# Relational GCN block and residual graph attention block over sorted edges

A Trainium2 kernel in Tile, and a series of changes to it. Each change is traced through the code, then its result is given.

The kernel packs 100000 edges and 6250 self edges into F32-ordered keys, sorts them on DVE with transposes on PE, and cuts them into 832 tiles of 128 edges. `Weave.run` interleaves the tracing of four generators: the first normalisation, the relation weights, the sort and the first message table. Each message layer then gathers table rows by indirect DMA on Pool, multiplies them by selection matrices built on Activation, and adds the PSUM windows into `acc` on DVE; the attention layers add a segmented softmax by scans, carried over 26 chunks. Tile supplies the semaphores and gives tiles their slots by tag, and a slot returns when every accessor of its tile is done. At the end `in_order` chains the instructions of DVE, Activation, PE and Pool in traced order, while SP stays free.

## The inputs

The reference program's inputs, by name, type and shape:

~~~text
x: float32 [6250, 128]
src: int32 [100000]
dst: int32 [100000]
edge_type_16: int32 [100000]
L0_gnn_basis1: float32 [8, 128, 128]
L0_gnn_w_comp1: float32 [16, 8]
L0_gnn_loop_w1: float32 [128, 128]
L0_gnn_bias1: float32 [128]
L0_gnn_basis2: float32 [8, 128, 128]
L0_gnn_w_comp2: float32 [16, 8]
L0_gnn_loop_w2: float32 [128, 128]
L0_gnn_bias2: float32 [128]
L1_gnn_W1: float32 [128, 128]
L1_gnn_a1_src: float32 [4, 32]
L1_gnn_a1_dst: float32 [4, 32]
L1_gnn_b1: float32 [128]
L1_gnn_g1: float32 [128]
L1_gnn_beta1: float32 [128]
L1_gnn_W2: float32 [128, 128]
L1_gnn_a2_src: float32 [4, 32]
L1_gnn_a2_dst: float32 [4, 32]
L1_gnn_b2: float32 [128]
L1_gnn_g2: float32 [128]
L1_gnn_beta2: float32 [128]
~~~

## The kernel

This version passes the check below.

~~~python
from contextlib import ExitStack
import concourse.bass as bass
import concourse.tile as tile
from concourse import mybir
from concourse.masks import make_identity
from concourse._compat import with_exitstack
F32 = mybir.dt.float32
I32 = mybir.dt.int32
BF16 = mybir.dt.bfloat16
AF = mybir.ActivationFunctionType
ALU = mybir.AluOpType
AX = mybir.AxisListType
DVE = mybir.EngineType.DVE
P = 128
N = 6250
E = 100000
D = 128
NB = 49
LAST = N - (NB - 1) * P
R = 17
NBASE = 8
H = 4
FH = D // H
DG = D + 2 * H
SW = 1024
SC = SW // P
NT = 832
TC = 32
NCH = NT // TC
NP = NT // SC
G = 16
GD = 8
AW = 6400
EPS = 1e-5
BIG = 1e30
KOFF = 32
KDST = 18
KREL = 13
PAD = (N + KOFF) << KDST
class Weave:
    def __init__(self):
        self.clock, self.now = {}, 0.0
    def run(self, *streams):
        todo = [[s, next(s), 0.0] for s in streams]
        while todo:
            def start(t):
                engine, cost, *after = t[1]
                return max([self.clock.get(engine, 0.0), t[2]] + [f() for f in after])
            t = min(todo, key=start)
            engine, cost = t[1][:2]
            self.now = self.clock[engine] = t[2] = start(t) + cost
            t[1] = next(t[0], None)
            if t[1] is None:
                todo.remove(t)
def column(t):
    return (t % SC) * NP + t // SC
class Gnn:
    def __init__(self, ctx, tc, a, out):
        self.tc, self.nc, self.a, self.out = tc, tc.nc, a, out
        pool = lambda name, bufs, **kw: ctx.enter_context(tc.tile_pool(name=name, bufs=bufs, **kw))
        self.const = pool("const", 1)
        self.small = pool("small", 2)
        self.dram = pool("dram", 1, space=bass.MemoryType.DRAM)
        self.psum = pool("psum", 8, space=bass.MemoryType.PSUM)
        self.pool = pool
    def in_order(self):
        last = {}
        for i in self.nc.cur_bb.bb.instructions:
            e = i.engine
            if e not in (DVE, mybir.EngineType.Activation, mybir.EngineType.PE, mybir.EngineType.Pool):
                continue
            if e in last:
                self.tc.add_manual_dep(i, last[e].name, mybir.DependencyInfo(
                    mybir.DependencyClass.NoSync, mybir.DependencyReason.DATA), reason="traced order")
            last[e] = i
    def ps(self):
        return self.psum.tile([P, 512], F32, name="ps")
    def flip(self, x, k, bit):
        if k == 0 or k == 16:
            low = 1 << bit(1 if k == 0 else 16)
            v = x.rearrange("p (h y l) -> p h y l", y=2, l=low)
            self.nc.vector.tensor_scalar_mul(v[:, :, 1, :], v[:, :, 1, :], -1.0)
            return
        lo, hi = sorted((bit(k), bit(k + 1)))
        if hi == lo + 1:
            v = x.rearrange("p (h y z l) -> p h y z l", y=2, z=2, l=1 << lo)
            for y in range(2):
                self.nc.vector.tensor_scalar_mul(v[:, :, y, 1 - y, :], v[:, :, y, 1 - y, :], -1.0)
        else:
            assert lo == 0 and (2 << hi) == SW
            v = x.rearrange("p (y m z) -> p y m z", y=2, z=2)
            for y in range(2):
                self.nc.vector.tensor_scalar_mul(v[:, y, :, 1 - y], v[:, y, :, 1 - y], -1.0)
    def exchange(self, pool, x, b):
        y = pool.tile([P, SW], F32, name="stage", bufs=4)
        xv = x.rearrange("p (h j l) -> p h j l", j=2, l=1 << b)
        yv = y.rearrange("p (h j l) -> p h j l", j=2, l=1 << b)
        self.nc.vector.tensor_tensor(yv[:, :, 0, :], xv[:, :, 0, :], xv[:, :, 1, :], ALU.min)
        self.nc.vector.tensor_tensor(yv[:, :, 1, :], xv[:, :, 0, :], xv[:, :, 1, :], ALU.max)
        return y
    def turn(self, pool, x):
        nc = self.nc
        y = pool.tile([P, SW], F32, name="stage", bufs=4)
        yield "PE", 2.0
        ps = [self.ps(), self.ps()]
        for b in range(SC):
            nc.tensor.transpose(ps[b // 4][:, b % 4 * P:(b % 4 + 1) * P], x[:, b * P:(b + 1) * P], self.ident)
        yield "DVE", 0.8
        nc.vector.tensor_copy(y[:, :512], ps[0])
        nc.scalar.copy(y[:, 512:], ps[1])
        self.turned = y
    def sort(self, pool, x):
        straight = lambda i: i
        turned = lambda i: i if i < 10 else i - 10
        for level in range(1, 18):
            top = level - 1
            if level >= 10:
                yield from self.turn(pool, x)
                x = self.turned
            yield "DVE", 0.5
            self.flip(x, level - 1, straight if level < 10 else turned)
            while level >= 10 and top >= 7:
                yield "DVE", 1.33
                x = self.exchange(pool, x, turned(top))
                top -= 1
            if level >= 10:
                yield from self.turn(pool, x)
                x = self.turned
            while top >= 0:
                yield "DVE", 1.33
                x = self.exchange(pool, x, top)
                top -= 1
        self.srt = x
    EP, EW = 125, E // 125
    def load_graph(self):
        nc, ld, sp = self.nc, {}, self.edges
        for q, name in ((nc.sync, "dst"), (nc.scalar, "edge_type_16"), (nc.sync, "src")):
            t = ld[name] = sp.tile([self.EP, self.EW], I32, name=name)
            q.dma_start(t, self.a[name].rearrange("(p f) -> p f", f=self.EW))
        n = N // self.EP
        self.key = sp.tile([P, SW], I32, name="key")
        nc.gpsimd.iota(self.key, pattern=[[0, SW]], base=PAD, channel_multiplier=0)
        self.self_d = sp.tile([self.EP, n], I32, name="self_d")
        nc.gpsimd.iota(self.self_d, pattern=[[1, n]], base=KOFF, channel_multiplier=n)
        self.self_s = sp.tile([self.EP, n], I32, name="self_s")
        nc.gpsimd.iota(self.self_s, pattern=[[1, n]], base=0, channel_multiplier=n)
        self.ld = ld
    def graph(self):
        nc, const, sp = self.nc, self.const, self.edges
        EP, EW, key = self.EP, self.EW, self.key
        self.keys = self.dram.tile([P * SW], I32, name="keys")
        dofs, rs, rl = self.ld["dst"], self.ld["src"], self.ld["edge_type_16"]
        yield "DVE", 3.5, lambda: 13.0
        nc.vector.tensor_scalar_add(dofs, dofs, float(KOFF))
        nc.vector.tensor_scalar_add(rl, rl, 1.0)
        nc.vector.scalar_tensor_tensor(rs, rl, KREL, rs, op0=ALU.logical_shift_left, op1=ALU.bitwise_or)
        nc.vector.scalar_tensor_tensor(key[:EP, :EW], dofs, KDST, rs,
                                       op0=ALU.logical_shift_left, op1=ALU.bitwise_or)
        nc.vector.scalar_tensor_tensor(key[:EP, EW:EW + N // EP], self.self_d, KDST, self.self_s,
                                       op0=ALU.logical_shift_left, op1=ALU.bitwise_or)
        yield from self.sort(sp, key.bitcast(F32))
        nc.sync.dma_start(self.keys.rearrange("(p f) -> p f", f=SW), self.srt.bitcast(I32))
        yield from self.turn(sp, self.srt)
        yield "DVE", 2.3
        turned = self.turned.bitcast(I32).rearrange("e (c p) -> e c p", p=P)[:, :, :NP]
        cols = lambda t: t.rearrange("e (c p) -> e c p", p=NP)
        self.src_i = const.tile([P, NT], I32, name="src_i")
        nc.vector.tensor_scalar(cols(self.src_i), turned, (1 << KREL) - 1, None, op0=ALU.bitwise_and)
        rel = sp.tile([P, SW], I32, name="stage", bufs=4)[:, :NT]
        nc.vector.tensor_scalar(cols(rel), turned, KREL, 31, op0=ALU.logical_shift_right, op1=ALU.bitwise_and)
        self.row_i = const.tile([P, NT], I32, name="row_i")
        nc.vector.scalar_tensor_tensor(self.row_i, self.src_i, float(R), rel, op0=ALU.mult, op1=ALU.add)
        dst_i = sp.tile([P, SW], I32, name="stage", bufs=4)[:, :NT]
        nc.vector.tensor_scalar(cols(dst_i), turned, KDST, None, op0=ALU.logical_shift_right)
        self.dst = sp.tile([P, NT], F32, name="dstf")
        nc.vector.tensor_scalar(self.dst, dst_i, -float(KOFF), float(N), op0=ALU.add, op1=ALU.min)
    order = staticmethod(lambda v: v.rearrange("o (c p) -> o p c", p=NP))
    by_tile = staticmethod(lambda v: v.rearrange("o (p c) -> o p c", c=SC))
    def windows(self):
        nc, const, dst = self.nc, self.const, self.dst
        order, by_tile = self.order, self.by_tile
        self.base = const.tile([1, NT], I32, name="base")
        nc.vector.tensor_copy(by_tile(self.base), order(dst[0:1, :]))
        self.behind = const.tile([P, NT], F32, name="behind")
        scratch = self.acc[0:1, 1, :]
        last, firsts, lasts = scratch[:, :NT], scratch[:, NT:2 * NT], scratch[:, 2 * NT:3 * NT + 1]
        flags = scratch[:, 4 * NT:6 * NT].rearrange("o (i t) -> o i t", i=2)
        for c in range(0, NT, NT // 2):
            w = slice(c, c + NT // 2)
            ps = self.ps()[:, :NT // 2]
            nc.tensor.matmul(ps, self.ones, dst[0:1, w], start=True, stop=True)
            nc.vector.tensor_sub(self.behind[:, w], ps, dst[:, w])
            ps = self.ps()[:, :NT // 2]
            nc.tensor.matmul(ps[:1, :], self.ident[:, P - 1:P], dst[:, w], start=True, stop=True)
            nc.vector.tensor_copy(last[:, w], ps[:1, :])
        nc.vector.tensor_copy(by_tile(firsts), order(dst[0:1, :]))
        nc.vector.memset(lasts[:, 0:1], -1.0)
        nc.vector.tensor_copy(by_tile(lasts[:, 1:]), order(last))
        nc.vector.tensor_tensor(flags[:, 0, :], firsts, lasts[:, :NT], ALU.is_equal)
        nc.vector.tensor_tensor(flags[:, 1, :], firsts, lasts[:, 1:], ALU.is_equal)
        self.both = const.tile([H, 2, NT], BF16, name="both")
        for i in range(2):
            for c in range(0, NT, NT // 2):
                w = slice(c, c + NT // 2)
                ps = self.ps()[:, :NT // 2]
                nc.tensor.matmul(ps[:H, :], self.ones[:, :H], flags[:, i, w], start=True, stop=True)
                nc.vector.tensor_copy(self.both[:, i, w], ps[:H, :])
    def chains(self, pool, scratch):
        nc, const = self.nc, self.const
        chunked = lambda t: t.rearrange("h (k t) -> h k t", t=TC)
        link, one = chunked(self.both[:, 0, :]), chunked(self.both[:, 1, :])
        self.link = link
        wide = [H, NCH, TC + 1]
        self.linkpen = const.tile(wide, BF16, name="linkpen")
        nc.vector.memset(self.linkpen, -BIG)
        lk = pool.tile([H, NCH, TC], F32, name="lk", bufs=1)
        nc.vector.tensor_scalar(lk, link, 1.0, BIG, op0=ALU.subtract, op1=ALU.mult)
        nc.vector.tensor_copy(self.linkpen[:, :, :TC], lk)
        yield
        self.through = const.tile(wide, BF16, name="through")
        nc.vector.memset(self.through, 0.0)
        nc.vector.tensor_mul(self.through[:, :, 1:], link, one)
        self.throughpen = const.tile(wide, BF16, name="throughpen")
        nc.vector.tensor_scalar(self.throughpen, self.through, 1.0, BIG, op0=ALU.subtract, op1=ALU.mult)
        yield
        self.backpen = const.tile(wide, BF16, name="backpen")
        nc.vector.memset(self.backpen, -BIG)
        nc.vector.tensor_scalar(self.backpen[:, :, :TC], one, 1.0, BIG, op0=ALU.subtract, op1=ALU.mult)
        nc.vector.tensor_add(self.backpen[:, :, :TC - 1], self.backpen[:, :, :TC - 1], self.linkpen[:, :, 1:TC])
        yield
        self.rows = const.tile([P, NCH, P], F32, name="rows")
        ri = scratch.bitcast(I32).rearrange("p (k e) -> p k e", e=P)
        kv = self.keys[:NT * P].rearrange("(k t e) -> t k e", t=TC, e=P)
        for h in range(H):
            nc.sync.dma_start(ri[h * TC:(h + 1) * TC], kv)
        for k in range(0, NCH, 2):
            yield
            nc.vector.tensor_scalar(ri[:, k:k + 2], ri[:, k:k + 2], KDST, None, op0=ALU.logical_shift_right)
            nc.vector.tensor_scalar_mul(self.rows[:, k:k + 2], ri[:, k:k + 2], BIG)
        self.rowlink = const.tile([P, NCH], F32, name="rowlink")
        for k in range(NCH):
            yield
            self.spread(self.rowlink[:, k:k + 1], lk[:, k, :])
    def gathered(self, out, cols):
        nc = self.nc
        m = len(cols)
        t = self.small.tile([P, m, TC], F32, name=f"sel{m}")
        for i, c in enumerate(cols):
            nc.vector.tensor_scalar(t[:, i, :], self.tile_of, c, None, op0=ALU.mult)
        nc.tensor.matmul(out, self.head_of, t.rearrange("p m t -> p (m t)"), start=True, stop=True)
    def own_tile(self, out, v):
        nc = self.nc
        t = self.small.tile([P, TC], F32, name="spread")
        nc.vector.tensor_mul(t, v, self.tile_of)
        nc.vector.tensor_reduce(out, t, AX.X, ALU.add)
    def spread(self, out, v):
        ps = self.ps()
        self.nc.tensor.matmul(ps[:, :TC], self.of_head, v, start=True, stop=True)
        self.own_tile(out, ps[:, :TC])
    def rsqrt(self, v):
        nc, small = self.nc, self.small
        shape = list(v.shape)
        t = [small.tile(shape, F32, name=f"rs{i}_{shape[1]}") for i in range(4)]
        nc.vector.tensor_scalar_add(t[0], v, EPS)
        nc.scalar.activation(t[1], t[0], AF.Sqrt)
        nc.vector.reciprocal(t[2], t[1])
        nc.vector.tensor_mul(t[3], t[2], t[2])
        nc.vector.tensor_mul(t[3], t[3], t[0])
        nc.vector.tensor_scalar(t[3], t[3], -0.5, 1.5, op0=ALU.mult, op1=ALU.add)
        nc.vector.tensor_mul(t[2], t[2], t[3])
        return t[2]
    def load_x(self, x, b0, nb):
        nc = self.nc
        full = nb if b0 + nb < NB else nb - 1
        r0, r1 = b0 * P, (b0 + full) * P
        nc.sync.dma_start(x[:, :full, :], self.a["x"][r0:r1, :].rearrange("(b p) d -> p b d", p=P))
        if full < nb:
            nc.vector.memset(x[:, full, :], 0.0)
            nc.sync.dma_start(x[:LAST, full, :], self.a["x"][r1:, :])
    def norm_stats(self, pool, x, nb):
        nc, tile = self.nc, lambda name: pool.tile([P, nb], F32, name=name)
        st = pool.tile([P, nb, nc.vector.BN_STATS_DIM], F32, name="ln_st")
        for b in range(nb):
            nc.vector.bn_stats(st[:, b, :], x[:, b, :])
        v = lambda i: st[:, :, i]
        m, d, q = tile("ln_m"), tile("ln_d"), tile("ln_q")
        nc.vector.tensor_sub(d, v(1), v(4))
        nc.vector.scalar_tensor_tensor(d, d, D / 4, d, op0=ALU.mult, op1=ALU.mult)
        nc.vector.tensor_add(q, v(2), v(5))
        nc.vector.tensor_add(m, v(1), v(4))
        nc.vector.tensor_add(q, q, d)
        nc.vector.tensor_scalar(q, q, 1.0 / D, EPS, op0=ALU.mult, op1=ALU.add)
        root = tile("ln_root")
        nc.scalar.activation(root, q, AF.Sqrt)
        return m, q, root
    def norm_factors(self, pool, stats):
        nc, (m, q, root) = self.nc, stats
        nb = m.shape[1]
        tile = lambda name: pool.tile([P, nb], F32, name=name)
        r, u, o = tile("ln_r"), tile("ln_u"), tile("ln_o")
        nc.vector.reciprocal(r, root)
        nc.vector.tensor_mul(u, r, r)
        nc.vector.tensor_mul(u, u, q)
        nc.vector.tensor_scalar(u, u, -0.5, 1.5, op0=ALU.mult, op1=ALU.add)
        nc.vector.tensor_mul(r, r, u)
        nc.vector.scalar_tensor_tensor(o, m, -0.5, r, op0=ALU.mult, op1=ALU.mult)
        return r, o
    def norm_apply(self, y, x, factors, nb):
        r, o = factors
        for b in range(nb):
            self.nc.scalar.activation(y[:, b, :], x[:, b, :], AF.Relu, scale=r[:, b:b + 1], bias=o[:, b:b + 1])
    def to_features(self, hT, y, b0, nb, copy):
        nc = self.nc
        for c0 in range(0, nb, 4):
            n = min(4, nb - c0)
            ps = self.ps()
            for b in range(n):
                nc.tensor.transpose(ps[:, b * P:(b + 1) * P], y[:, c0 + b, :], self.ident)
            copy(hT[:, (b0 + c0) * P:(b0 + c0 + n) * P], ps[:, :n * P])
    def first_norm(self, pool, hT, done):
        nc, loaded = self.nc, []
        def load(j):
            if j < 7:
                loaded.append(pool.tile([P, 7, D], F32, name="xs", bufs=3))
                self.load_x(loaded[j], j * 7, 7)
        for j in range(3):
            load(j)
        for j, b0 in enumerate(range(0, NB, 7)):
            xs = loaded[j]
            yield "DVE", 3.4, lambda t=19.0 + 5 * j: t
            stats = self.norm_stats(pool, xs, 7)
            yield "DVE", 1.1
            factors = self.norm_factors(pool, stats)
            y = pool.tile([P, 7, D], F32, name="y")
            self.norm_apply(y, xs, factors, 7)
            load(j + 3)
            yield "PE", 1.8, lambda t=self.weave.now + 2.0: t
            self.to_features(hT, y, b0, 7, nc.scalar.copy)
            done[j] = self.weave.now + 1.2
        yield "none", 0.0
    def gather(self, out, table, idx):
        self.nc.gpsimd.indirect_dma_start(
            out=out, out_offset=None, in_=table,
            in_offset=bass.IndirectOffsetOnAxis(ap=idx, axis=0))
    def bases(self, t0, n):
        _, v = self.nc.values_load_multi_w_load_instructions(
            self.base[0:1, t0:t0 + n], engines=[DVE], min_val=0, max_val=N,
            skip_runtime_bounds_check_because="nodes are at most N after the minimum with N")
        return v
    def selections(self, t0):
        nc = self.nc
        s = self.sel.tile([P, GD, P], F32, name="sel")
        for i in range(GD):
            c = column(t0 + i)
            nc.scalar.activation(s[:, i, :], self.window, AF.Abs, bias=self.behind[:, c:c + 1])
        nc.scalar.activation(s, s, AF.Relu, scale=-1.0, bias=1.0)
        return s
    def rgcn_weights(self, parts, basis, w_comp, loop_w, bias):
        nc, w = self.nc, self.weights
        bs = w.tile([P, NBASE, D], F32, name="basis")
        nc.scalar.dma_start(bs, basis.rearrange("b i o -> i b o"))
        wc = w.tile([P, R - 1, NBASE], F32, name="wc")
        nc.scalar.dma_start(wc.rearrange("p r b -> p (r b)"), w_comp.rearrange("r b -> (r b)").partition_broadcast(P))
        self.rbias = w.tile([P, 1], F32, name="rbias", bufs=2)
        with nc.allow_non_contiguous_dma(reason="one value per partition"):
            nc.scalar.dma_start(self.rbias, bias.rearrange("(p o) -> p o", o=1))
        wr = self.wr = w.tile([P, R, D], F32, name="wr")
        nc.scalar.dma_start(wr[:, 0, :], loop_w)
        for b in range(NBASE):
            yield "ACT", 4.5, lambda: 20.0
            part = wr[:, 1:, :] if b == 0 else parts()
            for r in range(R - 1):
                nc.scalar.activation(part[:, r, :], bs[:, b, :], AF.Copy, scale=wc[:, r, b:b + 1])
            for r in range(0, R - 1, 4) if b else ():
                if r % 8 == 0:
                    yield "DVE", 1.3
                nc.vector.tensor_add(wr[:, 1 + r:5 + r, :], wr[:, 1 + r:5 + r, :], part[:, r:r + 4, :])
        yield "none", 0.0
    def rgcn_table(self, hT, copies, done=None, wdone=None):
        nc = self.nc
        wf = self.wr.rearrange("p r o -> p (r o)")
        RD = R * D
        self.table = self.dram.tile([N * R, D], F32, name="rtable", bufs=2)
        tv = self.table.rearrange("(n r) o -> n (r o)", r=R)
        for b in range(NB):
            rows = P if b < NB - 1 else LAST
            tb = self.grp.tile([P, RD], F32, name="tb", tag="grp")
            for i, c in enumerate(range(0, RD, 512)):
                n = min(512, RD - c)
                yield "PE", 1.05 if n == 512 else 0.3, lambda: max(done[b // 7], wdone()) if done else 0.0
                ps = self.ps()
                nc.tensor.matmul(ps[:rows, :n], hT[:, b * P:b * P + rows], wf[:, c:c + n], start=True, stop=True)
                copies[i % len(copies)](tb[:rows, c:c + n], ps[:rows, :n])
            nc.sync.dma_start(tv[b * P:b * P + rows, :], tb[:rows, :])
        yield "none", 0.0
    def rgcn(self, acc, others=iter(())):
        nc, table = self.nc, self.table
        s = self.selections(0)
        for t0 in range(0, NT, G):
            v = self.grp.tile([P, G, D], F32, name="v", tag="grp")
            for i in range(G):
                c = column(t0 + i)
                self.gather(v[:, i, :], table, self.row_i[:, c:c + 1])
            at = self.bases(t0, G)
            for i in range(0, G, 4):
                if i % GD == 0:
                    now = s
                ps = self.ps()
                w = lambda j: ps[:, (j % 4) * P:(j % 4 + 1) * P]
                for j in range(i, i + 4):
                    nc.tensor.matmul(w(j), v[:, j, :], now[:, j % GD, :], start=True, stop=True)
                if i % GD == 0 and t0 + i + GD < NT:
                    s = self.selections(t0 + i + GD)
                for j in range(i, i + 4):
                    o = acc[:, bass.ds(at[j], P)]
                    nc.vector.tensor_add(o, o, w(j))
                next(others, None)
        for _ in others:
            pass
    def gat_weights(self, w, a_src, a_dst, b, gamma, beta):
        nc = self.nc
        wa = self.weights.tile([P, DG], F32, name="wa")
        nc.scalar.dma_start(wa[:, :D], w)
        for i, av in enumerate((a_src, a_dst)):
            ab = self.small.tile([P, D], F32, name="ab")
            nc.scalar.dma_start(ab, av.rearrange("h f -> (h f)").partition_broadcast(P))
            nc.vector.tensor_mul(ab, ab, wa[:, :D])
            nc.vector.tensor_reduce(wa[:, D + i * H:D + (i + 1) * H], ab.rearrange("p (h f) -> p h f", h=H),
                                    AX.X, ALU.add)
        cols = self.weights.tile([P, 3], F32, name="gcols", bufs=2)
        with nc.allow_non_contiguous_dma(reason="one value per partition"):
            for i, v in enumerate((b, gamma, beta)):
                nc.scalar.dma_start(cols[:, i:i + 1], v.rearrange("(p o) -> p o", o=1))
        return wa, cols
    def softmax(self, k):
        nc, t = self.nc, lambda name: self.soft.tile([P, P], F32, name=name)
        v, carry = self.v[k], self.carry
        dr = self.rows[:, k, :]
        cut = self.soft.tile([P, P + 1], F32, name="cut")
        nc.vector.tensor_copy(cut[:, 0:1], self.rowlink[:, k:k + 1])
        nc.vector.memset(cut[:, P:], 0.0)
        nc.vector.tensor_sub(cut[:, 1:P], dr[:, :P - 1], dr[:, 1:])
        same = t("same")
        nc.vector.tensor_scalar(same, cut[:, :P], 0.0, None, op0=ALU.is_equal)
        yield
        pens = t("pen0"), t("pen1")
        nc.vector.tensor_scalar(pens[0], dr, dr[:, 0:1], -1.0, op0=ALU.subtract, op1=ALU.mult)
        nc.vector.tensor_scalar(pens[1], dr, dr[:, P - 1:P], None, op0=ALU.subtract)
        yield
        ps = self.ps()
        for i in range(2):
            st = self.soft.tile([P, H, TC], F32, name=f"sd{i}")
            for z in range(2):
                nc.scalar.copy(st[:, :, z * G:(z + 1) * G],
                               v[z][:, :, D + i * H:D + (i + 1) * H].rearrange("p t h -> p h t"))
            nc.tensor.transpose(ps[:, i * P:(i + 1) * P], st.rearrange("p h t -> p (h t)"), self.ident)
        sT, dT = ps[:, :P], ps[:, P:2 * P]
        yield
        own = t("own")
        nc.vector.scalar_tensor_tensor(own, cut[:, :P], 0.0, dT, op0=ALU.is_lt, op1=ALU.mult)
        d = t("d")
        nc.vector.tensor_tensor_scan(d, same, own, 0.0, op0=ALU.mult, op1=ALU.add)
        cps = self.ps()
        self.gathered(cps[:H, :TC], [d[:, P - 1:P]])
        yield
        dl = self.chain.tile([H, TC + 1], F32, name="dl")
        nc.vector.tensor_copy(dl[:, 1:], cps[:H, :TC])
        nc.vector.tensor_copy(dl[:, 0:1], carry[0])
        dc = self.chain.tile([H, TC + 1], F32, name="dc")
        nc.vector.tensor_tensor_scan(dc, self.through[:, k, :], dl, 0.0, op0=ALU.mult, op1=ALU.add)
        df = self.chain.tile([H, TC], F32, name="df")
        nc.vector.tensor_mul(df, dc[:, :TC], self.link[:, k, :])
        ps = self.ps()
        nc.tensor.matmul(ps[:, :TC], self.of_head, df, start=True, stop=True)
        yield
        dcol = self.chain.tile([P, 1], F32, name="dcol")
        self.own_tile(dcol, ps[:, :TC])
        e = t("e")
        nc.vector.tensor_scalar(e, dr, dr[:, 0:1], dcol, op0=ALU.is_equal, op1=ALU.mult)
        nc.vector.tensor_add(e, e, d)
        nc.vector.tensor_add(e, e, sT)
        nc.vector.scalar_tensor_tensor(e, e, 0.2, e, op0=ALU.mult, op1=ALU.max)
        fwd, m = t("own"), t("m")
        nc.vector.tensor_tensor_scan(fwd, cut[:, :P], e, -BIG, op0=ALU.add, op1=ALU.max)
        nc.vector.tensor_tensor_scan(m[:, ::-1], cut[:, P:0:-1], fwd[:, ::-1], -BIG, op0=ALU.add, op1=ALU.max)
        cps = self.ps()
        self.gathered(cps[:H, :2 * TC], [m[:, 0:1], m[:, P - 1:P]])
        yield
        ml = self.chain.tile([H, 2, TC + 1], F32, name="ml")
        nc.vector.tensor_copy(ml[:, 0, :TC], cps[:H, :TC])
        nc.vector.memset(ml[:, 0, TC:], -BIG)
        nc.vector.tensor_copy(ml[:, 1, 1:], cps[:H, TC:2 * TC])
        nc.vector.tensor_copy(ml[:, 1, 0:1], carry[1])
        mc = self.chain.tile([H, 2, TC + 1], F32, name="mc")
        nc.vector.tensor_tensor_scan(mc[:, 0, ::-1], self.backpen[:, k, ::-1], ml[:, 0, ::-1], -BIG,
                                     op0=ALU.add, op1=ALU.max)
        nc.vector.tensor_tensor_scan(mc[:, 1, :], self.throughpen[:, k, :], ml[:, 1, :], -BIG,
                                     op0=ALU.add, op1=ALU.max)
        fb = self.chain.tile([H, 2, TC], F32, name="fb")
        nc.vector.tensor_add(fb[:, 0, :], mc[:, 1, :TC], self.linkpen[:, k, :TC])
        nc.vector.tensor_add(fb[:, 1, :TC - 1], mc[:, 0, 1:TC], self.linkpen[:, k, 1:TC])
        nc.vector.memset(fb[:, 1, TC - 1:], -BIG)
        ps = self.ps()
        nc.tensor.matmul(ps[:, :2 * TC], self.of_head, fb.rearrange("h i t -> h (i t)"), start=True, stop=True)
        sh = self.chain.tile([H, 1], F32, name="sh")
        nc.vector.tensor_sub(sh, carry[1], mc[:, 0, 0:1])
        nc.vector.tensor_scalar_min(sh, sh, 0.0)
        nc.scalar.activation(sh, sh, AF.Exp)
        nc.tensor.matmul(ps[:, 2 * TC:2 * TC + 1], self.of_head, sh, start=True, stop=True)
        yield
        cols = self.chain.tile([P, 2], F32, name="mcol")
        for i in range(2):
            self.own_tile(cols[:, i:i + 1], ps[:, i * TC:(i + 1) * TC])
        for i in range(2):
            nc.vector.scalar_tensor_tensor(m, pens[i], cols[:, i:i + 1], m, op0=ALU.add, op1=ALU.max)
        nc.vector.tensor_sub(e, e, m)
        self.shrink = self.chain.tile([P, 1], F32, name="shrink")
        nc.vector.tensor_copy(self.shrink, ps[:, 2 * TC:2 * TC + 1])
        nc.scalar.activation(e, e, AF.Exp)
        ps = self.ps()
        nc.tensor.transpose(ps[:, :P], e, self.ident)
        yield
        w = self.soft.tile([P, H, TC], F32, name="w")
        nc.scalar.copy(w.rearrange("p h t -> p (h t)"), ps[:, :P])
        self.w, self.carry = w, (dc[:, TC:], mc[:, 1, TC:])
    def sums(self, k, w, shrink):
        nc, v, Q = self.nc, self.v[k], 4
        def weight(t):
            x = v[t // G][:, t % G:t % G + Q, :D].rearrange("p t (h f) -> p t h f", h=H)
            wz = w[:, :, t:t + Q].rearrange("p h t -> p t h")
            nc.vector.tensor_mul(x, x, wz[:, :, :, None].to_broadcast([P, Q, H, FH]))
        def spread(t):
            we = self.wide.tile([P, GD, D], F32, name="we")
            nc.scalar.copy(we.rearrange("p t (h f) -> p t h f", h=H),
                           w[:, :, t:t + GD].rearrange("p h t -> p t h")[:, :, :, None].to_broadcast([P, GD, H, FH]))
            return we
        def add(t, at, ps):
            for j in range(2):
                o = self.acc[:, :, bass.ds(at[(t + j) % G], P)]
                nc.vector.tensor_add(o, o, ps[:, j * 2 * P:(j + 1) * 2 * P].rearrange("p (i w) -> p i w", i=2))
        we = spread(0)
        weight(0)
        late = None
        for t in range(0, TC, 2):
            if t % G == 0:
                at = self.bases(k * TC + t, G)
                if t == 0:
                    o = self.acc[:, :, bass.ds(at[0], 1)]
                    nc.vector.tensor_scalar(o, o, shrink, None, op0=ALU.mult)
            if t % GD == 0:
                s, e = self.s, we
            ps = self.ps()
            for j in range(2):
                x = ps[:, j * 2 * P:(j + 1) * 2 * P]
                i = t + j
                nc.tensor.matmul(x[:, :P], v[i // G][:, i % G, :D], s[:, i % GD, :], start=True, stop=True)
                nc.tensor.matmul(x[:, P:], e[:, i % GD, :], s[:, i % GD, :], start=True, stop=True)
            if t % GD == 0:
                if k * TC + t + GD < NT:
                    self.s = self.selections(k * TC + t + GD)
                if t + GD < TC:
                    we = spread(t + GD)
            if t % Q == 0 and t + Q < TC:
                weight(t + Q)
            if late:
                add(*late)
            late = (t, at, ps)
            if t % G == G - 2:
                add(*late)
                late = None
            yield
    def gat_table(self, hT, wa, table, b0, n):
        nc = self.nc
        tb = self.grp.tile([P, 10, DG], F32, name="gtb", tag="grp")
        for i in range(n):
            b = b0 + i
            rows = P if b < NB - 1 else LAST
            ps = self.ps()
            nc.tensor.matmul(ps[:rows, :DG], hT[:, b * P:b * P + rows], wa, start=True, stop=True)
            (nc.scalar.copy, nc.vector.tensor_copy)[i % 2](tb[:rows, i, :], ps[:rows, :DG])
        full = n if b0 + n < NB else n - 1
        r0 = b0 * P
        nc.sync.dma_start(table[r0:r0 + full * P, :].rearrange("(b p) d -> p b d", p=P), tb[:, :full, :])
        if full < n:
            nc.sync.dma_start(table[r0 + full * P:N, :], tb[:LAST, full, :])
    def gat(self, table, others=iter(())):
        nc = self.nc
        first = self.chain.tile([H, 2], F32, name="first")
        nc.vector.memset(first[:, 0:1], 0.0)
        nc.vector.memset(first[:, 1:2], -BIG)
        self.carry = (first[:, 0:1], first[:, 1:2])
        self.v = {}
        def gathers(k):
            self.v[k] = [self.grp.tile([P, G, DG], F32, name="v", tag="grp") for z in range(2)]
            for i in range(TC):
                c = column(k * TC + i)
                self.gather(self.v[k][i // G][:, i % G, :], table, self.src_i[:, c:c + 1])
        self.s = self.selections(0)
        gathers(0)
        for _ in self.softmax(0):
            pass
        for k in range(NCH):
            more = k + 1 < NCH
            if more:
                gathers(k + 1)
            adding = self.sums(k, self.w, self.shrink)
            soft = self.softmax(k + 1) if more else iter(())
            for step in range(TC // 2):
                next(adding)
                if step in (2, 4) or step >= TC // 4 - 1:
                    next(soft, None)
                next(others, None)
            for _ in adding:
                pass
            for _ in soft:
                pass
        for _ in others:
            pass
    PIECES = [(b, min(10, NB - b)) for b in range(0, NB, 10)]
    def bn_elu(self, cols, then):
        nc, small = self.nc, self.small
        num, den = self.acc[:, 0, :], self.acc[:, 1, :]
        pieces = [slice(b * P, min((b + n) * P, N)) for b, n in self.PIECES]
        rec = []
        for c in pieces:
            r = self.grp.tile([P, 10 * P], F32, name="rec", tag="grp")[:, :c.stop - c.start]
            nc.scalar.activation(r, den[:, c], AF.Ln)
            rec.append(r)
        for r in rec:
            nc.scalar.activation(r, r, AF.Exp, scale=-1.0)
        n = sum(-(-(c.stop - c.start) // 320) for c in pieces)
        st = small.tile([P, n, nc.vector.BN_STATS_DIM], F32, name="bn_st")
        i = 0
        for c, r in zip(pieces, rec):
            nc.vector.tensor_mul(den[:, c], den[:, c], r)
            nc.vector.scalar_tensor_tensor(num[:, c], den[:, c], 2.0, num[:, c], op0=ALU.subtract, op1=ALU.mult)
            nc.vector.tensor_mul(num[:, c], num[:, c], r)
            nc.scalar.activation(num[:, c], num[:, c], AF.Identity, scale=-1.0, bias=cols[:, 0:1])
        for c in pieces:
            for o in range(c.start, c.stop, 320):
                nc.vector.bn_stats(st[:, i, :], num[:, o:min(o + 320, c.stop)])
                i += 1
        mv = small.tile([P, nc.vector.BN_AGGR_DIM], F32, name="bn_mv")
        nc.vector.bn_aggr(mv, st)
        scale = small.tile([P, 1], F32, name="bn_scale")
        nc.vector.tensor_mul(scale, self.rsqrt(mv[:, 1:2]), cols[:, 1:2])
        beta = cols[:, 2:3]
        for (b0, nb), c in zip(self.PIECES, pieces):
            y, ex = num[:, c], den[:, c]
            nc.vector.tensor_scalar(y, y, mv[:, 0:1], scale, op0=ALU.subtract, op1=ALU.mult)
            nc.scalar.activation(ex, y, AF.Exp, bias=beta)
            nc.vector.tensor_scalar(y, y, beta, None, op0=ALU.add)
            nc.vector.tensor_scalar(ex, ex, 1.0, -1.0, op0=ALU.min, op1=ALU.add)
            nc.vector.tensor_max(y, y, ex)
            then(b0, nb)
    def run(self):
        nc, a, const = self.nc, self.a, self.const
        self.ident = const.tile([P, P], F32, name="ident")
        make_identity(nc, self.ident)
        self.window = const.tile([P, P], F32, name="window")
        nc.gpsimd.iota(self.window, pattern=[[1, P]], base=0, channel_multiplier=0,
                       allow_small_or_imprecise_dtypes=True)
        self.head_of = const.tile([P, H], F32, name="head_of")
        nc.vector.tensor_reduce(self.head_of, self.ident.rearrange("p (h t) -> p h t", t=TC), AX.X, ALU.add)
        self.tile_of = const.tile([P, TC], F32, name="tile_of")
        nc.vector.tensor_reduce(self.tile_of, self.ident.rearrange("p (h t) -> p t h", t=TC), AX.X, ALU.add)
        self.of_head = const.tile([H, P], F32, name="of_head")
        nc.vector.tensor_copy(self.of_head.rearrange("p (h t) -> p h t", t=TC),
                              self.ident[:H, :H, None].to_broadcast([H, H, TC]))
        self.ones = const.tile([1, P], F32, name="ones")
        nc.vector.memset(self.ones, 1.0)
        self.zero = const.tile([P, 1], F32, name="zero")
        nc.vector.memset(self.zero, 0.0)
        self.acc = const.tile([P, 2, AW], F32, name="acc")
        self.weights = self.pool("weights", 1)
        self.grp = self.pool("grp", 5)
        rel = lambda i: [a[f"L0_gnn_{k}{i}"] for k in ("basis", "w_comp", "loop_w", "bias")]
        att = lambda i: [a[f"L1_gnn_{k}"] for k in (f"W{i}", f"a{i}_src", f"a{i}_dst", f"b{i}", f"g{i}", f"beta{i}")]
        one, two = self.acc[:, 0, :], self.acc[:, 1, :]
        clear = lambda t: nc.scalar.copy(t, self.zero.to_broadcast([P, AW]))
        with self.tc.tile_pool(name="edges", bufs=1) as self.edges:
            self.load_graph()
            with self.tc.tile_pool(name="norm1", bufs=2) as pool:
                self.weave = Weave()
                late = float("inf")
                done, wdone = [late] * 7, [late]
                n = [0]
                def parts():
                    n[0] ^= 1
                    return two[:, n[0] * 2048:(n[0] + 1) * 2048].rearrange("p (r o) -> p r o", o=D)
                weights = self.rgcn_weights(parts, *rel(1))
                def weigh():
                    yield from weights
                    wdone[0] = self.weave.now
                    yield "none", 0.0
                def table():
                    yield "none", 0.0, lambda: wdone[0]
                    yield from self.rgcn_table(one, [nc.scalar.copy], done, lambda: wdone[0])
                self.weave.run(self.first_norm(pool, one, done), weigh(), self.graph(), table())
            self.windows()
            clear(two)
        self.sel = self.pool("sel", 3)
        self.x = self.pool("nodes", 1).tile([P, NB, D], F32, name="x")
        self.load_x(self.x, 0, NB)
        with self.tc.tile_pool(name="early", bufs=2) as pool:
            def early():
                for _ in self.rgcn_weights(lambda: pool.tile([P, R - 1, D], F32, name="wpart"), *rel(2)):
                    yield
                yield from self.chains(pool, one[:, :NCH * P])
                clear(one)
            bias = self.rbias
            self.rgcn(two, early())
        for b0, n in self.PIECES:
            c = slice(b0 * P, min((b0 + n) * P, N))
            nc.scalar.activation(two[:, c], two[:, c], AF.Relu, bias=bias)
        for _ in self.rgcn_table(two, [nc.vector.tensor_copy, nc.scalar.copy]):
            pass
        self.rgcn(one)
        bias = self.rbias
        wa, gcols = self.gat_weights(*att(1))
        table = self.dram.tile([N, DG], F32, name="gtable", bufs=2)
        with self.tc.tile_pool(name="norm2", bufs=2) as pool:
            def residual(b0):
                c = slice(b0 * P, min((b0 + 7) * P, N))
                nc.scalar.activation(one[:, c], one[:, c], AF.Relu, bias=bias)
                for c0 in range(b0, b0 + 7, 4):
                    n = min(4, b0 + 7 - c0)
                    ps = self.ps()
                    for b in range(n):
                        nc.tensor.transpose(ps[:, b * P:(b + 1) * P], one[:, (c0 + b) * P:(c0 + b + 1) * P], self.ident)
                    xv = self.x[:, c0:c0 + n, :]
                    nc.vector.tensor_add(xv, xv, ps[:, :n * P].rearrange("p (b d) -> p b d", d=D))
                return self.norm_stats(pool, self.x[:, b0:b0 + 7, :], 7)
            stats = residual(0)
            for b0 in range(0, NB, 7):
                nxt = residual(b0 + 7) if b0 + 7 < NB else None
                y = pool.tile([P, 7, D], F32, name="y")
                self.norm_apply(y, self.x[:, b0:b0 + 7, :], self.norm_factors(pool, stats), 7)
                self.to_features(two, y, b0, 7, nc.scalar.copy)
                self.gat_table(two, wa, table, b0, 7)
                stats = nxt
        self.soft = self.pool("soft", 2)
        self.chain = self.pool("chain", 3)
        self.wide = self.pool("wide", 2)
        clear(one)
        clear(two)
        self.gat(table)
        wa, gcols2 = self.gat_weights(*att(2))
        table = self.dram.tile([N, DG], F32, name="gtable", bufs=2)
        self.bn_elu(gcols, lambda b0, n: self.gat_table(one, wa, table, b0, n))
        clear(two)
        clear(one)
        self.gat(table)
        def finish(b0, n):
            o = self.grp.tile([P, 10, D], F32, name="o", tag="grp")
            for c0 in range(b0, b0 + n, 4):
                m = min(4, b0 + n - c0)
                ps = self.ps()
                for b in range(c0, c0 + m):
                    rows = P if b < NB - 1 else LAST
                    nc.tensor.transpose(ps[:rows, (b - c0) * P:(b - c0 + 1) * P], one[:, b * P:b * P + rows], self.ident)
                full = m if c0 + m < NB else m - 1
                i = c0 - b0
                if full:
                    nc.vector.tensor_add(o[:, i:i + full, :], self.x[:, c0:c0 + full, :],
                                         ps[:, :full * P].rearrange("p (b d) -> p b d", d=D))
                if full < m:
                    nc.vector.tensor_add(o[:LAST, i + full, :], self.x[:LAST, c0 + full, :],
                                         ps[:LAST, full * P:(full + 1) * P])
            full = n if b0 + n < NB else n - 1
            nc.sync.dma_start(self.out[b0 * P:(b0 + full) * P, :].rearrange("(b p) d -> p b d", p=P), o[:, :full, :])
            if full < n:
                nc.sync.dma_start(self.out[(b0 + full) * P:N, :], o[:LAST, full, :])
        self.bn_elu(gcols2, finish)
        self.in_order()
@with_exitstack
def gnn_kernel(ctx: ExitStack, tc: tile.TileContext, a: dict, out: bass.AP):
    Gnn(ctx, tc, a, out).run()
_INS = ["x", "src", "dst", "edge_type_16"]
_INS += [f"L0_gnn_{k}{i}" for i in (1, 2) for k in ("basis", "w_comp", "loop_w", "bias")]
_INS += [f"L1_gnn_{k}" for i in (1, 2) for k in (f"W{i}", f"a{i}_src", f"a{i}_dst", f"b{i}", f"g{i}", f"beta{i}")]
def kernel(**inputs):
    import numpy as _np
    import concourse.bacc as _bacc
    import concourse.tile as _tile
    from concourse import mybir as _mybir
    from concourse.bass_utils import run_bass_kernel_spmd as _run
    nc = _bacc.Bacc("TRN2", target_bir_lowering=False, num_devices=1)
    arrays, args = {}, {}
    for name in _INS:
        v = _np.ascontiguousarray(inputs[name])
        arrays[f"in_{name}_dram"] = v
        args[name] = nc.dram_tensor(f"in_{name}_dram", v.shape, _mybir.dt.from_np(v.dtype), kind="ExternalInput").ap()
    out = nc.dram_tensor("out_0_dram", (N, D), F32, kind="ExternalOutput").ap()
    with _tile.TileContext(nc) as tc:
        gnn_kernel(tc, args, out)
    r = _run(nc, [arrays], core_ids=[0])
    return r.results[0]["out_0_dram"]
~~~

## The check

Each version is built for the chip and then run in the instruction-level simulator with its race detector on. The run must end, and the outputs must be finite and agree with the reference within bounds. A version can fail by a data race (a PSUM bank conflict among them), a semaphore race, a deadlock, NaN or inf, wrong values, a read of memory that it has not written, or a refusal by the build. The simulator fills memory that was never written with NaN and refuses most reads of bytes that still belong to an earlier tile. Tile gives a tile its slot at its first write; tiles of one tag take their slots in the order in which the code first writes them, while other ready work may be reordered; a deadlock over slots is found when the kernel is built.

## Change 1, to the kernel above

This one passes the check and is taken as given; a later change starts from it.

~~~diff
--- before.py
+++ after.py
@@ -327,14 +327,14 @@
             load(j)
         for j, b0 in enumerate(range(0, NB, 7)):
             xs = loaded[j]
-            yield "DVE", 3.4, lambda t=19.0 + 5 * j: t
+            yield "DVE", 3.4, lambda: 19.0 + 5 * j
             stats = self.norm_stats(pool, xs, 7)
             yield "DVE", 1.1
             factors = self.norm_factors(pool, stats)
             y = pool.tile([P, 7, D], F32, name="y")
             self.norm_apply(y, xs, factors, 7)
             load(j + 3)
-            yield "PE", 1.8, lambda t=self.weave.now + 2.0: t
+            yield "PE", 1.8, lambda: self.weave.now + 2.0
             self.to_features(hT, y, b0, 7, nc.scalar.copy)
             done[j] = self.weave.now + 1.2
         yield "none", 0.0
~~~

## Change 2, to the kernel above

~~~diff
--- before.py
+++ after.py
@@ -213,7 +213,7 @@
         wide = [H, NCH, TC + 1]
         self.linkpen = const.tile(wide, BF16, name="linkpen")
         nc.vector.memset(self.linkpen, -BIG)
-        lk = pool.tile([H, NCH, TC], F32, name="lk", bufs=1)
+        lk = pool.tile([H, NCH, TC], F32, name="lk")
         nc.vector.tensor_scalar(lk, link, 1.0, BIG, op0=ALU.subtract, op1=ALU.mult)
         nc.vector.tensor_copy(self.linkpen[:, :, :TC], lk)
         yield
~~~

The change drops `bufs=1` from the tile `lk` in `chains`, so its tag takes the default count of the pool passed in, `early`, which is 2. Two things are to be checked: whether SBUF holds the second `lk` slot beside every pool open while `early` is open, and whether the one `lk` written stays valid until the last `self.spread` into `rowlink` reads it.

`lk` is `[H, NCH, TC]` in F32, so a slot takes 26 × 32 × 4 = 3328 bytes per partition and two take 6656. With slots rounded to 32 bytes, the SBUF pools open beside `early` are `const` at 90432, `small` at 3392, `weights` at 13984, `grp` at 5 × 8704, `sel` at 3 × 4096 and `nodes` at 25088, together 188704. `early` adds two `wpart` slots of 8192 and the 6656, which makes 211744 bytes, or 206.8 KiB. The Trainium skill, page "SBUF — State Buffer", gives about 208 KiB usable. `edges` and `norm1` are already closed, and `soft`, `chain` and `wide` open later, so the pool fits.

`chains` runs once, from `early()`, and calls `pool.tile` for `lk` once. No other tile carries that tag, so the second slot stays empty and nothing can take the first. The 26 calls `self.spread(self.rowlink[:, k:k + 1], lk[:, k, :])` are accessors that delay the release, and `next(others, None)` in `rgcn` runs them inside the `with` block. Each read finds the written values.

Verdict: it passes the check.

Result: the version passed the check.

## Change 3, to the kernel above

~~~diff
--- before.py
+++ after.py
@@ -681,6 +681,10 @@
         with self.tc.tile_pool(name="edges", bufs=1) as self.edges:
             self.load_graph()
             with self.tc.tile_pool(name="norm1", bufs=2) as pool:
+                self.xs = []
+                for b0 in range(0, NB, 7):
+                    self.xs.append(pool.tile([P, 7, D], F32, name="xs", bufs=3))
+                    self.load_x(self.xs[-1], b0, 7)
                 self.weave = Weave()
                 late = float("inf")
                 done, wdone = [late] * 7, [late]
~~~

The change allocates and loads seven `xs` tiles into `self.xs` before the weave starts, while `first_norm` still allocates and loads its own under that tag. Two things are to be checked: whether each of the seven gives up its slot among the three without needing a later instruction, and whether the `memset` in `load_x` for the last tile can run where `in_order` places it on DVE.

Each of the first six tiles in `self.xs` has one accessor, the load `nc.sync.dma_start(x[:, :full, :], ...)` from `a["x"]`. No line reads `self.xs`, because `first_norm` still takes `xs = loaded[j]`. The loads are on SP, which `in_order` does not chain. Tiles 1 to 3 take the three slots, each slot returns when its load lands, tiles 4 to 6 follow, and tile 7 takes the next one. No release among the six needs a compute engine.

For the seventh call `b0` is 42 and `full` is 6, so `load_x` traces a `memset` on DVE and a load of 106 rows. `load_graph` traces only DMAs and Pool iotas, so the `memset` stands on DVE behind constant setup such as `nc.vector.memset(self.zero, 0.0)` and ahead of every `bn_stats`. It waits for tile 7's slot, which needs loads alone, so DVE passes it. Tile orders the two overlapping writes. The tiles of `first_norm` come next under the tag, and each `load(j + 3)` is traced after `norm_apply` has read tile `j`, so three slots suffice.

Verdict: it passes the check.

Result: the version passed the check.

## Change 4, on top of change 3

~~~diff
--- before.py
+++ after.py
@@ -327,14 +327,14 @@
             load(j)
         for j, b0 in enumerate(range(0, NB, 7)):
             xs = loaded[j]
-            yield "DVE", 3.4, lambda t=19.0 + 5 * j: t
+            yield "DVE", 3.4, lambda: 19.0 + 5 * j
             stats = self.norm_stats(pool, xs, 7)
             yield "DVE", 1.1
             factors = self.norm_factors(pool, stats)
             y = pool.tile([P, 7, D], F32, name="y")
             self.norm_apply(y, xs, factors, 7)
             load(j + 3)
-            yield "PE", 1.8, lambda t=self.weave.now + 2.0: t
+            yield "PE", 1.8, lambda: self.weave.now + 2.0
             self.to_features(hT, y, b0, 7, nc.scalar.copy)
             done[j] = self.weave.now + 1.2
         yield "none", 0.0
~~~

The change makes the two timing lambdas in `first_norm` read `j` and `self.weave.now` at call time rather than from default arguments. Two things are to be checked: whether the order `Weave.run` picks with a moving `self.weave.now` still traces `to_features` before the `rgcn_table` matmuls that read its columns of `hT`, and whether `j` is unchanged whenever the first lambda is called.

`done` starts as seven infinities and `wdone` as one. A step of `rgcn_table` carries `lambda: max(done[b // 7], wdone())`, so its start is infinite until `done[b // 7]` is set. That line comes after `to_features` has traced blocks `7j` to `7j + 6`, the columns those matmuls read. `Weave.run` takes the smallest start, and `first_norm`, `weigh` and `graph` always offer finite ones: their constants 19.0 + 5j, 20.0 and 13.0, engine clocks, or `self.weave.now + 2.0`. A moving `now` may let other steps go first, yet an infinite step never beats a finite one. While `first_norm` remains it is finite, and once it has ended all seven entries are set. The other streams have finitely many steps, so it is reached.

`start(t)` calls the functions in `t[1]`, the tuple of the yield where that generator is suspended. `j` belongs to the frame of `first_norm`; `load` has its own parameter of that name. The loop advances `j` only after two further yields have replaced `t[1]`. Every call for step `j` therefore returns 19.0 + 5j.

Verdict: it passes the check.

Result: the version passed the check.

## Change 5, on top of change 4

~~~diff
--- before.py
+++ after.py
@@ -318,22 +318,15 @@
                 nc.tensor.transpose(ps[:, b * P:(b + 1) * P], y[:, c0 + b, :], self.ident)
             copy(hT[:, (b0 + c0) * P:(b0 + c0 + n) * P], ps[:, :n * P])
     def first_norm(self, pool, hT, done):
-        nc, loaded = self.nc, []
-        def load(j):
-            if j < 7:
-                loaded.append(pool.tile([P, 7, D], F32, name="xs", bufs=3))
-                self.load_x(loaded[j], j * 7, 7)
-        for j in range(3):
-            load(j)
+        nc = self.nc
         for j, b0 in enumerate(range(0, NB, 7)):
-            xs = loaded[j]
+            xs = self.xs[j]
             yield "DVE", 3.4, lambda: 19.0 + 5 * j
             stats = self.norm_stats(pool, xs, 7)
             yield "DVE", 1.1
             factors = self.norm_factors(pool, stats)
             y = pool.tile([P, 7, D], F32, name="y")
             self.norm_apply(y, xs, factors, 7)
-            load(j + 3)
             yield "PE", 1.8, lambda: self.weave.now + 2.0
             self.to_features(hT, y, b0, 7, nc.scalar.copy)
             done[j] = self.weave.now + 1.2
@@ -361,7 +354,7 @@
         nc.scalar.dma_start(bs, basis.rearrange("b i o -> i b o"))
         wc = w.tile([P, R - 1, NBASE], F32, name="wc")
         nc.scalar.dma_start(wc.rearrange("p r b -> p (r b)"), w_comp.rearrange("r b -> (r b)").partition_broadcast(P))
-        self.rbias = w.tile([P, 1], F32, name="rbias", bufs=2)
+        self.rbias = w.tile([P, 1], F32, name="rbias")
         with nc.allow_non_contiguous_dma(reason="one value per partition"):
             nc.scalar.dma_start(self.rbias, bias.rearrange("(p o) -> p o", o=1))
         wr = self.wr = w.tile([P, R, D], F32, name="wr")
@@ -427,7 +420,7 @@
             nc.vector.tensor_mul(ab, ab, wa[:, :D])
             nc.vector.tensor_reduce(wa[:, D + i * H:D + (i + 1) * H], ab.rearrange("p (h f) -> p h f", h=H),
                                     AX.X, ALU.add)
-        cols = self.weights.tile([P, 3], F32, name="gcols", bufs=2)
+        cols = self.weights.tile([P, 3], F32, name="gcols")
         with nc.allow_non_contiguous_dma(reason="one value per partition"):
             for i, v in enumerate((b, gamma, beta)):
                 nc.scalar.dma_start(cols[:, i:i + 1], v.rearrange("(p o) -> p o", o=1))
~~~

The change makes `first_norm` read the preloaded `self.xs` tiles instead of loading its own, and drops `bufs=2` from `rbias` and `gcols`. Two things are to be checked: whether the `load_x` `memset` of the seventh `xs` tile can get one of three slots before the DVE work traced after it, and whether each second `rbias` and `gcols` load can get its slot without waiting on later-traced reads.

`xs = self.xs[j]` makes `norm_stats` and `norm_apply` readers of the preloaded tiles, seven under a tag with `bufs=3`. Tiles 1, 2 and 3 take the slots, and the load of tile 4 needs one back. Tile 1 gives its slot up after its `bn_stats` on DVE and its `norm_apply` on Activation, which needs factors from DVE. The seventh `load_x` call has `full` equal to 6 and traces a `memset` on DVE before the weave, so `in_order` puts every `bn_stats` behind it. That `memset` needs tile 7's slot, and tile 7 is first written after tile 4. The circle is closed: tile 4 waits for the `bn_stats` of tiles 1 to 3, these for the `memset`, and the `memset` for tile 4.

The single slots of `rbias` and `gcols` are further faults. The second `rbias` load, in `early()`, precedes on Activation the Relu that reads the first, and `gat_weights(*att(2))` likewise precedes `bn_elu(gcols, ...)`. Both stand behind `norm_apply` on Activation, which never runs, so the `xs` circle stops the build first.

Verdict: it deadlocks.

Result: the version deadlocked.

~~~text
DeadlockException: Deadlock detected!
Tile xs_114 (needed by I-115, InstDMACopy from kernel.py::276) is waiting for a slot of tag 'xs' (without tag= or offset=, a tile's tag is its name) of pool 'norm1' (bufs=3); all of that tag's slots are held by xs_108, xs_110, xs_112.
If the tiles on a line above must be live at the same time, raise bufs= for their tag or give some of them another tag.
  line 792, in kernel: with _tile.TileContext(nc) as tc:
~~~

## Change 6, on top of change 1

~~~diff
--- before.py
+++ after.py
@@ -427,7 +427,7 @@
             nc.vector.tensor_mul(ab, ab, wa[:, :D])
             nc.vector.tensor_reduce(wa[:, D + i * H:D + (i + 1) * H], ab.rearrange("p (h f) -> p h f", h=H),
                                     AX.X, ALU.add)
-        cols = self.weights.tile([P, 3], F32, name="gcols", bufs=2)
+        cols = self.weights.tile([P, 3], F32, name="gcols")
         with nc.allow_non_contiguous_dma(reason="one value per partition"):
             for i, v in enumerate((b, gamma, beta)):
                 nc.scalar.dma_start(cols[:, i:i + 1], v.rearrange("(p o) -> p o", o=1))
~~~

The change drops `bufs=2` from the `gcols` tile in `gat_weights`, so its tag takes the default count of the `weights` pool, a single slot. Two things are to be checked: whether the Activation-queue loads for `gcols2` can proceed under `in_order` given where the last reads of `gcols` are traced, and whether `bn_elu(gcols, ...)` reads the first layer's bias, gamma and beta throughout.

`wa, gcols2 = self.gat_weights(*att(2))` stands after `self.gat(table)` and before `self.bn_elu(gcols, ...)`. Its three loads into `cols` go through `nc.scalar.dma_start`, and `in_order` chains Activation in traced order. All reads of the first `gcols` lie in `bn_elu`: `bias=cols[:, 0:1]` in the `AF.Identity` activation, `cols[:, 1:2]` in a DVE multiply, and `beta` in the `AF.Exp` activation and a DVE add. The tag now has one slot, held by the first tile until these reads are done. The first of the three loads waits for that slot. The `AF.Identity` and `AF.Exp` activations wait behind the load, so the slot never returns. With one slot and two tiles live at once, the circle is closed and the build finds a deadlock.

`bn_elu` receives the Python object `gcols`, still the first layer's tile, and Tile does not give its slot away before its accessors finish. Its bias, gamma and beta would be the first layer's throughout. No wrong value arises, because the reads never run.

Verdict: it deadlocks.

Result: the version deadlocked.

~~~text
DeadlockException: Deadlock detected!
Tile gcols_29385 (needed by I-29386, InstDMACopy from kernel.py::433) is waiting for a slot of tag 'gcols' (without tag= or offset=, a tile's tag is its name) of pool 'weights' (bufs=1); all of that tag's slots are held by gcols_17779.
If the tiles on a line above must be live at the same time, raise bufs= for their tag or give some of them another tag.
  line 795, in kernel: with _tile.TileContext(nc) as tc:
~~~
